# A change to a kernel

A Trainium2 kernel in raw Bass. Each change is traced through the code before it is run; then its result is given, and at the end why.

## The inputs

The reference program's inputs, by name, type and shape:

~~~text
x: float32 [4, 256, 256]
cond_2048: float32 [4, 256]
L0_cond_rms_weight: float32 [256]
L0_cond_Wk: float32 [256, 256]
L0_cond_Wo: float32 [256, 256]
L0_cond_ln_gamma: float32 [256]
L0_cond_ln_beta: float32 [256]
L0_ffn_Wr: float32 [256, 8]
L0_ffn_We: float32 [8, 256, 256]
L0_ffn_be: float32 [8, 256]
~~~

## The kernel

This version passes the check below. Parts that the changes do not touch are left out, as marked.

~~~python
from contextlib import ExitStack
import concourse.bass as bass
from concourse import mybir
P = 128
F32 = mybir.dt.float32
F32R = mybir.dt.float32r
BF16 = mybir.dt.bfloat16
U32 = mybir.dt.uint32
ALU = mybir.AluOpType
ACT = mybir.ActivationFunctionType
AX_X = mybir.AxisListType.X
class Counted:
    def __init__(self, engine, semaphore):
        self.engine, self.semaphore, self.value = engine, semaphore, 0
    def mark(self, instruction):
        instruction.then_inc(self.semaphore, 1)
        self.value = self.value + 1
        return self.value
    def link(self, instruction):
        self.engine.wait_ge(self.semaphore, self.mark(instruction))
def adaln_ffn_kernel(
    nc: bass.Bass,
# ... lines 23 to 33 left out
):
    B, S, H = x.shape
    E, _, F = We.shape
    N_BLOCKS = 8
    LAYER = 1
    EPS = 1e-6
    T = B * S // P
    C = H // P
    NB = B * N_BLOCKS
    PB = P // NB
    BP = P // B
    BANKS = E * F // 512
    EB = E // BANKS
    PAIRS = T // 2
    LO_DVE = (0, 4)
    WARM = (6, 10, 6, 3, 1)
    Q = 32
    assert C == 2 and F == 256 and BANKS == 4 and EB == 2 and T == 8
    x_v = x.rearrange("b s h -> (b s) h").rearrange("(p t) h -> p t h", t=T)
    out_v = out.rearrange("b s h -> (b s) h").rearrange("(p t) h -> p t h", t=T)
    halves = "(c p) -> c p"
    ctx = ExitStack()
    with ctx:
        def sb(name, shape, dt=F32):
            return ctx.enter_context(nc.sbuf_tensor(name, shape, dt))
        def sem(name):
            return ctx.enter_context(nc.semaphore(name))
        x_sb = sb("x_sb", [P, T, H])
        x1 = sb("x1", [P, T, H])
        out_sb = sb("out_sb", [P, T, F])
        wk_sb = sb("wk_sb", [P, C, H])
        wo_sb = sb("wo_sb", [P, C, H])
        wkT = sb("wkT", [P, C, H])
        woT = sb("woT", [P, C, H])
        vec_rows = sb("vec_rows", [4 * C, P])
        vec = sb("vec", [P, 4 * C])
        kq = sb("kq", [P, C])
        u_sb = sb("u_sb", [P, C])
        x_pair = sb("x_pair", [P, 2, 2, H])
# ... lines 73 to 87 left out
        ident = sb("ident", [P, P])
# ... lines 89 to 93 left out
        mv = sb("mv", [P, T, 2])
        v_ln = sb("v_ln", [P, T])
        y0 = sb("y0", [P, T])
        y_a = sb("y_a", [P, T])
        y_b = sb("y_b", [P, T])
        y_c = sb("y_c", [P, T])
        rstd = sb("rstd", [P, T])
        z = sb("z", [P, 2, H])
        h32 = sb("h32", [P, 2, C, P])
        h_hi = sb("h_hi", [P, 2, C, P], F32R)
        h_lo = sb("h_lo", [P, 2, C, P], F32R)
        we_sb = sb("we_sb", [P, E, C, F])
        we_hi = sb("we_hi", [P, E, C, F], F32R)
        we_lo = sb("we_lo", [P, E, C, F], F32R)
        wr_sb = sb("wr_sb", [P, C, E])
        wr_2 = sb("wr_2", [P, C, 2, E], F32R)
        be_sb = sb("be_sb", [3 * Q, F])
        be_3 = sb("be_3", [3 * Q, F], F32R)
# ... lines 112 to 124 left out
        acc = sb("acc", [P, 2, F])
        stage = sb("stage", [P, 2, 5, F])
        part = sb("part", [P, 2, 4, F])
        bank = [ctx.enter_context(nc.psum_tensor(f"bank{n}", [P, 512], F32)) for n in range(8)]
        ring = bank[0:BANKS]
        ps_zT, ps_bias, ps_small, ps_proj = bank[4], bank[5], bank[6], bank[7]
        LOGITS, GATES_T = slice(0, 2 * E), slice(P, 2 * P)
        x_in = [sem(f"x_in{i}") for i in range(PAIRS)]
        wk_in, wo_in, vec_in, wr_in, be_in = (sem("wk_in"), sem("wo_in"), sem("vec_in"), sem("wr_in"),
                                             sem("be_in"))
        affine_in = sem("affine_in")
        we_in = [sem(f"we_in{e}") for e in range(E)]
        const_ready = sem("const_ready")
        pool_done, dve_done, act_done = sem("pool_done"), sem("dve_done"), sem("act_done")
        vecT_ready, vec_ready = sem("vecT_ready"), sem("vec_ready")
        wkT_raw, wkT_ready = sem("wkT_raw"), sem("wkT_ready")
        woT_raw, woT_ready = sem("woT_raw"), sem("woT_ready")
        kq_ready, u_raw, u_ready = sem("kq_ready"), sem("u_raw"), sem("u_ready")
# ... lines 143 to 145 left out
        x1_0_ready, proj_copied, x1_ready = sem("x1_0_ready"), sem("proj_copied"), sem("x1_ready")
        h0_ready, zeros_ready, be_ready = sem("h0_ready"), sem("zeros_ready"), sem("be_ready")
# ... lines 148 to 150 left out
        var_ready, y0_ready = sem("var_ready"), sem("y0_ready")
        wr_ready, we_hi_ready, we_lo_ready, we_lo_dve = (
            sem("wr_ready"), sem("we_hi_ready"), sem("we_lo_ready"), sem("we_lo_dve"))
        z_ready, zT_ready, h_ready = sem("z_ready"), sem("zT_ready"), sem("h_ready")
        hi_ready, lo_ready = sem("hi_ready"), sem("lo_ready")
# ... lines 156 to 159 left out
        bias_ready, bias_staged = sem("bias_ready"), sem("bias_staged")
        bank_ready = [sem(f"bank_ready{n}") for n in range(BANKS)]
        bank_free = [sem(f"bank_free{n}") for n in range(BANKS)]
        part_ready, last_ready = sem("part_ready"), sem("last_ready")
        out_ready, stored = sem("out_ready"), sem("stored")
        def expert_ps(t, e):
            if isinstance(t, int) and t == T - 1 and e == E - 1:
                return ring[0], 0
            return ring[e // EB], e % EB * F
        block = ctx.enter_context(nc.Block())
        def half(vector, row):
            return vec_rows[C * row:C * (row + 1), :], vector.rearrange(halves, p=P)
        @block.sync
        def _(sp):
            for i in range(PAIRS):
                sp.dma_start(x_sb[:, 2 * i:2 * i + 2, :], x_v[:, 2 * i:2 * i + 2, :]).then_inc(x_in[i], 16)
            sp.dma_start(wo_sb[:], Wo.rearrange("(c p) h -> p c h", p=P)).then_inc(wo_in, 16)
            for e in range(E):
                sp.dma_start(we_sb[:, e], We[e].rearrange("(c p) f -> p c f", p=P)).then_inc(we_in[e], 16)
            with sp.Fori(0, PAIRS - 1) as i:
                sp.wait_ge(out_ready, 2 * i + 2)
                sp.dma_start(out_v[:, bass.ds(2 * i, 2), :], out_sb[:, bass.ds(2 * i, 2), :]).then_inc(stored, 16)
            for t in (T - 2, T - 1):
                sp.wait_ge(out_ready, t + 1)
                sp.dma_start(out_v[:, t, :], out_sb[:, t, :]).then_inc(stored, 16)
            sp.wait_ge(stored, 16 * (PAIRS + 1))
        @block.gpsimd
        def _(pool):
# ... lines 188 to 197 left out
            nc.gpsimd.affine_select(out=blk_sel[:], in_=ones[:, 0:NB], compare_op=ALU.is_ge, fill=0.0, base=0,
                                    pattern=[[-PB, NB]], channel_multiplier=1).then_inc(pool_done, 1)
            pool.wait_ge(pool_done, 2)
            nc.gpsimd.affine_select(out=blk_sel[:], in_=blk_sel[:], compare_op=ALU.is_ge, fill=0.0, base=PB - 1,
                                    pattern=[[PB, NB]], channel_multiplier=-1).then_inc(const_ready, 1)
            for row, vector in enumerate((ln_gamma, ln_beta)):
                pool.dma_start(*half(vector, row)).then_inc(affine_in, 16)
            pool.wait_ge(zeros_ready, 1)
            for q in range(3):
                pool.dma_start(be_sb[q * Q:q * Q + E, :], be).then_inc(be_in, 16)
            pool.dma_start(wr_sb[:], Wr.rearrange("(c p) e -> p c e", p=P)).then_inc(wr_in, 16)
            for e in range(E):
# ... lines 210 to 216 left out
            SUMS = 4
            def sum_up(t, s, done):
                pool.wait_ge(bank_free[1], t + 1)
                nc.gpsimd.tensor_add(part[:, s, 0], stage[:, s, 0], stage[:, s, 1]).then_inc(pool_done, 1)
                pool.wait_ge(bank_free[2], t + 1)
                pool.wait_ge(pool_done, done + 1)
                nc.gpsimd.tensor_add(part[:, s, 1], acc[:, s], part[:, s, 0]).then_inc(pool_done, 1)
                pool.wait_ge(bias_staged, t + 1)
                pool.wait_ge(pool_done, done + 2)
                nc.gpsimd.tensor_add(part[:, s, 2], stage[:, s, 2], part[:, s, 1]).then_inc(pool_done, 1)
                pool.wait_ge(bank_free[3], t + 1)
                pool.wait_ge(pool_done, done + 3)
                nc.gpsimd.tensor_add(part[:, s, 3], stage[:, s, 3], part[:, s, 2]).then_inc(pool_done, 1)
                pool.wait_ge(pool_done, done + 4)
                nc.gpsimd.tensor_add(out_sb[:, t, :], stage[:, s, 4], part[:, s, 3]).then_inc(out_ready, 1)
            with pool.Fori(0, PAIRS - 1) as i:
                sum_up(2 * i, 0, 2 + SUMS * (2 * i))
                sum_up(2 * i + 1, 1, 2 + SUMS * (2 * i + 1))
            sum_up(T - 2, 0, 2 + SUMS * (T - 2))
            pool.wait_ge(bank_free[1], T)
            nc.gpsimd.tensor_add(part[:, 1, 0], stage[:, 1, 0], stage[:, 1, 1]).then_inc(pool_done, 1)
            pool.wait_ge(bias_staged, T)
            pool.wait_ge(pool_done, 2 + SUMS * (T - 1) + 1)
            nc.gpsimd.tensor_add(part[:, 1, 1], stage[:, 1, 2], part[:, 1, 0]).then_inc(part_ready, 1)
        @block.scalar
        def _(act):
            act.dma_start(wk_sb[:], Wk.rearrange("(c p) h -> p c h", p=P)).then_inc(wk_in, 16)
            for row, vector in enumerate((rms_weight, cond[LAYER])):
                act.dma_start(*half(vector, 2 + row)).then_inc(vec_in, 16)
            nc.scalar.preload_act_table_set("natural_log_exp_and_others")
            def high_weights(e):
                act.wait_ge(we_in[e], 16)
                nc.scalar.copy(we_hi[:, e], we_sb[:, e]).then_inc(we_hi_ready, 1)
            act.wait_ge(wkT_raw, 1)
            nc.scalar.activation(wkT[:].rearrange("p c h -> p (c h)"), bank[0][:], ACT.Identity).then_inc(wkT_ready, 1)
            act.wait_ge(woT_raw, 1)
            nc.scalar.activation(woT[:].rearrange("p c h -> p (c h)"), bank[1][:], ACT.Identity).then_inc(woT_ready, 1)
            high_weights(0)
            act.wait_ge(keys_ready, 1)
            nc.scalar.activation(to_sum[:, :, 0], bank[5][:, 0:C * NB].rearrange("p (c n) -> p c n", c=C),
                                 ACT.Square).then_inc(key_sq_ready, 1)
            high_weights(1)
            act.wait_ge(key_sums_ready, 1)
            nc.scalar.activation(k_ln[:], bank[6][:, 0:NB], ACT.Ln, bias=eps[:], scale=1.0 / H).then_inc(act_done, 1)
            act.wait_ge(act_done, 1)
            nc.scalar.activation(k_rstd[:], k_ln[:], ACT.Exp, scale=-0.5).then_inc(k_rstd_ready, 1)
            high_weights(2)
            act.wait_ge(score_ready, 1)
            nc.scalar.activation(prob[:], score_c[:], ACT.Exp).then_inc(prob_ready, 1)
            for e in range(3, E):
                high_weights(e)
            def rstd_start(k, t0, t1):
                act.wait_ge(var_ready, k)
                nc.scalar.activation(v_ln[:, t0:t1], mv[:, t0:t1, 1], ACT.Ln, bias=eps[:]).then_inc(act_done, 1)
                act.wait_ge(act_done, k + 1)
                nc.scalar.activation(y0[:, t0:t1], v_ln[:, t0:t1], ACT.Exp, scale=-0.5).then_inc(y0_ready, 1)
            def scale_shift(u, s):
                act.wait_ge(zT_ready, u + 1)
                if not isinstance(u, int) or u >= 2:
                    act.wait_ge(lo_ready, u - 1)
                for c in range(C):
                    last = nc.scalar.activation(h32[:, s, c], ps_zT[:, c * P:(c + 1) * P], ACT.Identity,
                                                bias=vec[:, C + c:C + c + 1], scale=vec[:, c:c + 1])
                last.then_inc(h_ready, 1)
            def second_gate(u, s):
                act.wait_ge(top_ready, u + 1)
                nc.scalar.activation(e_2nd[:, s], top_v[:, s, 0:1], ACT.Exp, bias=top_v[:, s, 1:2],
                                     scale=-1.0).then_inc(e_ready, 1)
            def copy_gatesT(t, s):
                act.wait_ge(gatesT_raw, t + 1)
                nc.scalar.activation(gatesT[:, s], ps_small[0:3 * Q, GATES_T], ACT.Identity).then_inc(gatesT_ready, 1)
            def gated(t, s, n, k):
                act.wait_ge(bank_ready[n], t + 1)
                for j in range(EB):
                    e = EB * n + j
                    last = nc.scalar.activation(stage[:, s, k + j], ring[n][:, j * F:(j + 1) * F], ACT.Copy,
                                                scale=gates[:, s, e:e + 1])
                last.then_inc(bank_free[n], 1)
            def stage_bias(t, s):
                act.wait_ge(bias_ready, t + 1)
                nc.scalar.activation(stage[:, s, 2], ps_bias[:, 0:F], ACT.Identity).then_inc(bias_staged, 1)
            act.wait_ge(x1_0_ready, 1)
            nc.scalar.activation(proj_sb[:], ps_proj[:, 0:H], ACT.Identity).then_inc(proj_copied, 1)
            rstd_start(1, 0, 1)
            act.wait_ge(vec_ready, 1)
            act.wait_ge(zT_ready, 1)
            nc.scalar.activation(h32[:, 0, 0], ps_zT[:, 0:P], ACT.Identity, bias=vec[:, C:C + 1],
                                 scale=vec[:, 0:1]).then_inc(h_ready, 1)
            rstd_start(2, 1, 2)
            def step(t, s, last):
                if not last:
                    scale_shift(t + 1, 1 - s)
                if isinstance(t, int) and t == 0:
                    second_gate(0, 0)
                    rstd_start(3, 2, 4)
                copy_gatesT(t, s)
                if not isinstance(t, int) or t >= 2:
                    act.wait_ge(out_ready, t - 1)
                gated(t, s, 1, 0)
                if isinstance(t, int) and t == 0:
                    rstd_start(4, 4, T)
                stage_bias(t, s)
                if not last:
                    second_gate(t + 1, 1 - s)
                    gated(t, s, 3, 3)
            step(0, 0, False)
            step(1, 1, False)
            with act.Fori(1, PAIRS - 1) as i:
                step(2 * i, 0, False)
                step(2 * i + 1, 1, False)
            step(T - 2, 0, False)
            step(T - 1, 1, True)
        @block.vector
        def _(dve):
            own = Counted(dve, dve_done)
# ... lines 332 to 334 left out
            link(nc.vector.tensor_add(x_pair[:, 0], x_sb[:, 0:2], x_sb[:, 2:4]))
            dve.wait_ge(x_in[2], 16)
            link(nc.vector.tensor_add(x_pair[:, 1], x_pair[:, 0], x_sb[:, 4:6]))
            dve.wait_ge(vecT_ready, 1)
            nc.vector.tensor_copy(vec[:], bank[2][:, 0:4 * C]).then_inc(vec_ready, 1)
            dve.wait_ge(vec_ready, 1)
            nc.vector.tensor_tensor(kq[:], vec[:, 2 * C:3 * C], vec[:, 3 * C:4 * C], ALU.mult).then_inc(kq_ready, 1)
            dve.wait_ge(x_in[3], 16)
            link(nc.vector.tensor_add(x_pair[:, 0], x_pair[:, 1], x_sb[:, 6:8]))
            nc.vector.tensor_add(x_sum[:], x_pair[:, 0, 0], x_pair[:, 0, 1]).then_inc(x_sum_ready, 1)
# ... lines 345 to 350 left out
            for c in range(C):
                last = nc.vector.tensor_scalar(to_sum[:, c, 1], blkT[:, c], u_sb[:, c:c + 1], None, ALU.mult)
            last.then_inc(ub_ready, 1)
            dve.wait_ge(wr_in, 16)
            dve.wait_ge(be_in, 16 * 3)
            nc.vector.tensor_copy(wr_2[:, :, 0], wr_sb[:])
            link(nc.vector.tensor_copy(be_3[:], be_sb[:]))
            nc.vector.tensor_sub(wr_2[:, :, 1], wr_sb[:], wr_2[:, :, 0].bitcast(F32)).then_inc(wr_ready, 1)
            nc.vector.tensor_sub(be_3[Q:2 * Q], be_sb[Q:2 * Q], be_3[Q:2 * Q].bitcast(F32)).then_inc(be_ready, 1)
            def low_weights(e):
                dve.wait_ge(we_hi_ready, e + 1)
                nc.vector.tensor_sub(we_lo[:, e], we_sb[:, e], we_hi[:, e].bitcast(F32)).then_inc(we_lo_dve, 1)
            low_weights(LO_DVE[0])
            dve.wait_ge(k_rstd_ready, 1)
            link(nc.vector.tensor_tensor(score[:], bank[6][:, NB:2 * NB], k_rstd[:], ALU.mult))
            by_seq = "p (b n) -> p b n"
# ... lines 367 to 378 left out
            nc.vector.tensor_tensor(att_bc[:].rearrange("p c (b r) -> p c b r", b=B),
                                    attended[:].unsqueeze(3).to_broadcast([P, C, B, BP]),
                                    prob_rec[:].unsqueeze(1).unsqueeze(3).to_broadcast([P, C, B, BP]),
                                    ALU.mult).then_inc(att_ready, 1)
            def token_stats(tiles):
                for t in tiles:
                    last = nc.vector.bn_stats(stats[:, t], x1[:, t])
                link(last)
                for t in tiles:
                    last = nc.vector.bn_aggr(mv[:, t], stats[:, t])
                last.then_inc(var_ready, 1)
            def refine(k, t0, t1):
                ts = slice(t0, t1)
                dve.wait_ge(var_ready, k)
                dve.wait_ge(y0_ready, k)
                link(nc.vector.tensor_tensor(y_a[:, ts], y0[:, ts], y0[:, ts], ALU.mult))
                link(nc.vector.scalar_tensor_tensor(out=y_b[:, ts], in0=mv[:, ts, 1], scalar=EPS, in1=y_a[:, ts],
                                                    op0=ALU.add, op1=ALU.mult))
                link(nc.vector.tensor_scalar(y_c[:, ts], y_b[:, ts], -0.5, 1.5, ALU.mult, ALU.add))
                link(nc.vector.tensor_tensor(rstd[:, ts], y0[:, ts], y_c[:, ts], ALU.mult))
            def normalise(u, s):
                if not isinstance(u, int) or u >= 2:
                    dve.wait_ge(zT_ready, u - 1)
                nc.vector.tensor_scalar(z[:, s], x1[:, u], mv[:, u, 0:1], rstd[:, bass.ds(u, 1)],
                                        ALU.subtract, ALU.mult).then_inc(z_ready, 1)
# ... lines 404 to 438 left out
            def gated_sum(t, s, e, before, to):
                ps, at = expert_ps(t, e)
                return nc.vector.scalar_tensor_tensor(out=to, in0=ps[:, at:at + F], scalar=gates[:, s, e:e + 1],
                                                      in1=before, op0=ALU.mult, op1=ALU.add)
            def add_gated(t, s, n):
                dve.wait_ge(bank_ready[n], t + 1)
                e = EB * n
                link(gated_sum(t, s, e, x_sb[:, t] if n == 0 else acc[:, s], acc[:, s]))
                gated_sum(t, s, e + 1, acc[:, s], acc[:, s]).then_inc(bank_free[n], 1)
                dve.wait_ge(bank_free[n], t + 1)
            low_weights(LO_DVE[1])
            dve.wait_ge(proj_ready, 1)
            nc.vector.tensor_add(x1[:, 0], x_sb[:, 0], ps_proj[:, 0:H]).then_inc(x1_0_ready, 1)
            dve.wait_ge(x1_0_ready, 1)
            token_stats([0])
            dve.wait_ge(proj_copied, 1)
            link(nc.vector.tensor_add(x1[:, 1], x_sb[:, 1], proj_sb[:]))
            refine(1, 0, 1)
            normalise(0, 0)
            token_stats([1])
            dve.wait_ge(zT_ready, 1)
            nc.vector.tensor_scalar(h32[:, 0, 1], bank[5][:, 0:P], vec[:, 1:2], vec[:, C + 1:C + 2], ALU.mult,
                                    ALU.add).then_inc(h0_ready, 1)
            split(0, 0)
            refine(2, 1, 2)
            normalise(1, 1)
            def step(t, s, last):
                if isinstance(t, int) and t == 0:
                    gate(0, 0, top_two(0, 0))
                if not last:
                    split(t + 1, 1 - s)
                dve.wait_ge(gates_ready, t + 1)
                if not isinstance(t, int) or t >= 2:
                    dve.wait_ge(out_ready, t - 1)
                if isinstance(t, int) and t == 0:
                    dve.wait_ge(x1_ready, 2)
                    token_stats((2, 3))
                add_gated(t, s, 0)
                if isinstance(t, int) and t == 0:
                    refine(3, 2, 4)
                    dve.wait_ge(x1_ready, T - 2)
                    token_stats(range(4, T))
                if isinstance(t, int) and t == 1:
                    refine(4, 4, T)
                if not isinstance(t, int) or t < T - 2:
                    normalise(t + 2, s)
                add_gated(t, s, 2)
                if not last:
                    gate(t + 1, 1 - s, top_two(t + 1, 1 - s))
            step(0, 0, False)
            step(1, 1, False)
            base, STEP = own.value, 8
            with dve.Fori(1, PAIRS - 1) as i:
# ... lines 492 to 495 left out
            step(T - 2, 0, False)
            assert own.value == base + 2 * STEP * (PAIRS - 2) + STEP
            step(T - 1, 1, True)
            dve.wait_ge(part_ready, 1)
            link(nc.vector.tensor_add(acc[:, 1], acc[:, 1], part[:, 1, 1]))
            dve.wait_ge(last_ready, 1)
            link(gated_sum(T - 1, 1, E - 2, acc[:, 1], acc[:, 1]))
            dve.wait_ge(last_ready, 2)
            gated_sum(T - 1, 1, E - 1, acc[:, 1], out_sb[:, T - 1]).then_inc(out_ready, 1)
        @block.tensor
        def _(pe):
            def transpose_weights(dst, w):
                for c in range(C):
                    for k in range(C):
                        last = nc.tensor.transpose(dst[:, c * H + k * P:c * H + (k + 1) * P],
                                                   w[:, k, c * P:(c + 1) * P], ident[:])
                return last
            def keep_warm(n):
                for _ in range(n):
                    nc.tensor.matmul(ring[BANKS - 1][:], warm[:, 0:P], warm[:], start=True, stop=True)
            pe.wait_ge(warm_ready, 1)
            pe.wait_ge(const_ready, 1)
            pe.wait_ge(wk_in, 16)
            transpose_weights(bank[0], wk_sb).then_inc(wkT_raw, 1)
            keep_warm(WARM[3])
            pe.wait_ge(vec_in, 16 * 2)
            pe.wait_ge(affine_in, 16 * 2)
            nc.tensor.transpose(bank[2][:, 0:4 * C], vec_rows[:], ident[0:4 * C, 0:4 * C]).then_inc(vecT_ready, 1)
            pe.wait_ge(wo_in, 16)
            transpose_weights(bank[1], wo_sb).then_inc(woT_raw, 1)
            pe.wait_ge(kq_ready, 1)
            for c in range(C):
                for k in range(C):
                    last = nc.tensor.matmul(bank[2][:, c:c + 1], wk_sb[:, k, c * P:(c + 1) * P], kq[:, k:k + 1],
                                            start=(k == 0), stop=(k == C - 1))
            last.then_inc(u_raw, 1)
            keep_warm(WARM[4])
            pe.wait_ge(x_sum_ready, 1)
            for c in range(C):
                last = nc.tensor.matmul(bank[4][:, c * NB:(c + 1) * NB], x_sum[:, c * P:(c + 1) * P], blk_sel[:],
                                        start=True, stop=True)
            last.then_inc(blk_raw, 1)
            pe.wait_ge(blk_ready, 1)
            pe.wait_ge(wkT_ready, 1)
            for k in range(C):
                for c in range(C):
# ... lines 542 to 547 left out
                last = nc.tensor.matmul(bank[6][:, 0:2 * NB], ones[:], to_sum[:, c].rearrange("p a n -> p (a n)"),
                                        start=(c == 0), stop=(c == C - 1))
            last.then_inc(key_sums_ready, 1)
            keep_warm(WARM[0])
            pe.wait_ge(woT_ready, 1)
            pe.wait_ge(att_ready, 1)
            for c in range(C):
                last = nc.tensor.matmul(ps_proj[:, 0:H], att_bc[:, c], woT[:, c], start=(c == 0), stop=(c == C - 1))
            last.then_inc(proj_ready, 1)
            def transpose_tile(u, s):
                pe.wait_ge(z_ready, u + 1)
                for c in range(C):
                    dst = bank[5][:, 0:P] if c and isinstance(u, int) and u == 0 else ps_zT[:, c * P:(c + 1) * P]
                    last = nc.tensor.transpose(dst, z[:, s, c * P:(c + 1) * P], ident[:])
                last.then_inc(zT_ready, 1)
            TERMS = 3 * C
            ROUTES = 2 * C
            def route(u, s, k):
                c, h = k // 2, (h_hi, h_lo)[k % 2]
                if k == 0:
                    pe.wait_ge(lo_ready, u + 1)
                    if not isinstance(u, int) or u >= 1:
                        pe.wait_ge(gatesT_ready, u)
                ins = nc.tensor.matmul(ps_small[:, LOGITS], h[:, s, c], wr_2[:, c].rearrange("p a e -> p (a e)"),
                                       start=(k == 0), stop=(k == ROUTES - 1))
                if k == ROUTES - 1:
                    ins.then_inc(logits_ready, 1)
            def transpose_gates(t, s):
                pe.wait_ge(parts_ready, t + 1)
                nc.tensor.transpose(ps_small[0:3 * Q, GATES_T], gates_3[:, s], ident[:]).then_inc(gatesT_raw, 1)
            def bias(t, s):
                pe.wait_ge(gatesT_ready, t + 1)
                if not isinstance(t, int) or t >= 1:
                    pe.wait_ge(bias_staged, t)
                else:
                    pe.wait_ge(be_ready, 1)
                nc.tensor.matmul(ps_bias[:, 0:F], gatesT[:, s], be_3[:], start=True, stop=True).then_inc(bias_ready, 1)
            def experts(t, s, n, between=()):
                if not isinstance(t, int) or t >= 1:
                    pe.wait_ge(bank_free[n], t)
                else:
                    es = range(EB * (n + 1))
                    pe.wait_ge(we_lo_ready, sum(e not in LO_DVE for e in es))
                    pe.wait_ge(we_lo_dve, sum(e in LO_DVE for e in es))
                terms = [(h, w, c) for c in range(C) for h, w in ((h_hi, we_hi), (h_hi, we_lo), (h_lo, we_hi))]
                for k, (h, w, c) in enumerate(terms):
                    ins = nc.tensor.matmul(ring[n][:], h[:, s, c], w[:, EB * n:EB * (n + 1), c],
                                           start=(k == 0), stop=(k == TERMS - 1))
                    if k == TERMS - 1:
                        ins.then_inc(bank_ready[n], 1)
                    for at, issue in between:
                        if at == k:
                            issue()
            def routing(u, s, k0):
                return [(k0 + k, lambda k=k: route(u, s, k)) for k in range(ROUTES)]
            def last_experts(t, s):
                pe.wait_ge(bank_free[BANKS - 1], t)
                pe.wait_ge(bank_free[0], t + 1)
                for e in (E - 2, E - 1):
                    ps, at = expert_ps(t, e)
                    terms = [(h, w, c) for c in range(C) for h, w in ((h_hi, we_hi), (h_hi, we_lo), (h_lo, we_hi))]
                    for k, (h, w, c) in enumerate(terms):
                        ins = nc.tensor.matmul(ps[:, at:at + F], h[:, s, c], w[:, e, c],
                                               start=(k == 0), stop=(k == TERMS - 1))
                    ins.then_inc(last_ready, 1)
            def step(t, s, last):
                first = isinstance(t, int) and t == 0
                next_tile = (2, lambda: transpose_tile(t + 1, 1 - s))
                turn_gates = (3, lambda: transpose_gates(t, s))
                if first:
                    for k in range(ROUTES):
                        route(0, 0, k)
                    experts(0, 0, 0, [next_tile])
                    experts(0, 0, 1)
                    experts(0, 0, 2, [turn_gates])
                    experts(0, 0, 3, routing(1, 1, 0) + [(TERMS - 1, lambda: bias(0, 0))])
                elif last:
                    experts(t, s, 0)
                    experts(t, s, 1, [turn_gates])
                    experts(t, s, 2, [(2, lambda: bias(t, s))])
                    last_experts(t, s)
                else:
                    experts(t, s, 0, [next_tile])
                    experts(t, s, 1, [turn_gates])
                    experts(t, s, 2, routing(t + 1, 1 - s, 1))
                    experts(t, s, 3, [(1, lambda: bias(t, s))])
            keep_warm(WARM[1])
            transpose_tile(0, 0)
            pe.wait_ge(wr_ready, 1)
            keep_warm(WARM[2])
            pe.wait_ge(lo_ready, 1)
            step(0, 0, False)
            step(1, 1, False)
            with pe.Fori(1, PAIRS - 1) as i:
# ... lines 642 to 645 left out
_INS = ['x', 'cond_2048', 'L0_cond_rms_weight', 'L0_cond_Wk', 'L0_cond_Wo', 'L0_cond_ln_gamma', 'L0_cond_ln_beta',
        'L0_ffn_Wr', 'L0_ffn_We', 'L0_ffn_be']
_OUTS = [((4, 256, 256), 'float32')]
def kernel(**inputs):
# ... lines 650 to 655 left out
    for name in _INS:
        a = _np.ascontiguousarray(inputs[name])
        arrays[f"in_{name}_dram"] = a
        args.append(nc.dram_tensor(f"in_{name}_dram", a.shape, _mybir.dt.from_np(a.dtype), kind="ExternalInput").ap())
    for i, (shape, dtype) in enumerate(_OUTS):
        dt = _mybir.dt.from_np(_np.dtype(dtype))
        args.append(nc.dram_tensor(f"out_{i}_dram", shape, dt, kind="ExternalOutput").ap())
# ... lines 663 to 667 left out
~~~

## The check

Each version is built for the chip and then run in the instruction-level simulator with its race detector on. The run must end, and the outputs must be finite and agree with the reference within bounds. A version can fail by a data race, a semaphore race, a deadlock, NaN or inf, wrong values, a read of memory that it has not written, or a refusal by the build. The simulator fills memory that was never written with NaN and refuses most reads of bytes that still belong to an earlier tile.

## Change 1, to the kernel above

~~~diff
--- before.py
+++ after.py
@@ -45,8 +45,8 @@
     BANKS = E * F // 512
     EB = E // BANKS
     PAIRS = T // 2
-    LO_DVE = (0, 4)
-    WARM = (6, 10, 6, 3, 1)
+    LO_DVE = (0,)
+    WARM = (6, 10, 4, 3, 1)
     Q = 32
     assert C == 2 and F == 256 and BANKS == 4 and EB == 2 and T == 8
     x_v = x.rearrange("b s h -> (b s) h").rearrange("(p t) h -> p t h", t=T)
@@ -65,8 +65,10 @@
         wo_sb = sb("wo_sb", [P, C, H])
         wkT = sb("wkT", [P, C, H])
         woT = sb("woT", [P, C, H])
-        vec_rows = sb("vec_rows", [4 * C, P])
-        vec = sb("vec", [P, 4 * C])
+        key_rows = sb("key_rows", [2 * C, P])
+        key_vec = sb("key_vec", [P, 2 * C])
+        affine_rows = sb("affine_rows", [2 * C, P])
+        affine = sb("affine", [P, 2 * C])
         kq = sb("kq", [P, C])
         u_sb = sb("u_sb", [P, C])
         x_pair = sb("x_pair", [P, 2, 2, H])
@@ -94,9 +96,9 @@
         mv = sb("mv", [P, T, 2])
         v_ln = sb("v_ln", [P, T])
         y0 = sb("y0", [P, T])
+        v_half = sb("v_half", [P, T])
         y_a = sb("y_a", [P, T])
         y_b = sb("y_b", [P, T])
-        y_c = sb("y_c", [P, T])
         rstd = sb("rstd", [P, T])
         z = sb("z", [P, 2, H])
         h32 = sb("h32", [P, 2, C, P])
@@ -130,13 +132,14 @@
         ps_zT, ps_bias, ps_small, ps_proj = bank[4], bank[5], bank[6], bank[7]
         LOGITS, GATES_T = slice(0, 2 * E), slice(P, 2 * P)
         x_in = [sem(f"x_in{i}") for i in range(PAIRS)]
-        wk_in, wo_in, vec_in, wr_in, be_in = (sem("wk_in"), sem("wo_in"), sem("vec_in"), sem("wr_in"),
+        wk_in, wo_in, key_in, wr_in, be_in = (sem("wk_in"), sem("wo_in"), sem("key_in"), sem("wr_in"),
                                              sem("be_in"))
         affine_in = sem("affine_in")
         we_in = [sem(f"we_in{e}") for e in range(E)]
         const_ready = sem("const_ready")
         pool_done, dve_done, act_done = sem("pool_done"), sem("dve_done"), sem("act_done")
-        vecT_ready, vec_ready = sem("vecT_ready"), sem("vec_ready")
+        key_vec_raw, key_vec_ready = sem("key_vec_raw"), sem("key_vec_ready")
+        affine_raw, affine_ready = sem("affine_raw"), sem("affine_ready")
         wkT_raw, wkT_ready = sem("wkT_raw"), sem("wkT_ready")
         woT_raw, woT_ready = sem("woT_raw"), sem("woT_ready")
         kq_ready, u_raw, u_ready = sem("kq_ready"), sem("u_raw"), sem("u_ready")
@@ -160,15 +163,15 @@
         bias_ready, bias_staged = sem("bias_ready"), sem("bias_staged")
         bank_ready = [sem(f"bank_ready{n}") for n in range(BANKS)]
         bank_free = [sem(f"bank_free{n}") for n in range(BANKS)]
-        part_ready, last_ready = sem("part_ready"), sem("last_ready")
+        last_ready, last_summed = sem("last_ready"), sem("last_summed")
         out_ready, stored = sem("out_ready"), sem("stored")
         def expert_ps(t, e):
             if isinstance(t, int) and t == T - 1 and e == E - 1:
                 return ring[0], 0
             return ring[e // EB], e % EB * F
         block = ctx.enter_context(nc.Block())
-        def half(vector, row):
-            return vec_rows[C * row:C * (row + 1), :], vector.rearrange(halves, p=P)
+        def half(rows, vector, k):
+            return rows[C * k:C * (k + 1), :], vector.rearrange(halves, p=P)
         @block.sync
         def _(sp):
             for i in range(PAIRS):
@@ -179,8 +182,8 @@
             with sp.Fori(0, PAIRS - 1) as i:
                 sp.wait_ge(out_ready, 2 * i + 2)
                 sp.dma_start(out_v[:, bass.ds(2 * i, 2), :], out_sb[:, bass.ds(2 * i, 2), :]).then_inc(stored, 16)
-            for t in (T - 2, T - 1):
-                sp.wait_ge(out_ready, t + 1)
+            for t, summed, count in ((T - 2, out_ready, T - 1), (T - 1, last_summed, 1)):
+                sp.wait_ge(summed, count)
                 sp.dma_start(out_v[:, t, :], out_sb[:, t, :]).then_inc(stored, 16)
             sp.wait_ge(stored, 16 * (PAIRS + 1))
         @block.gpsimd
@@ -201,7 +204,7 @@
             nc.gpsimd.affine_select(out=blk_sel[:], in_=blk_sel[:], compare_op=ALU.is_ge, fill=0.0, base=PB - 1,
                                     pattern=[[PB, NB]], channel_multiplier=-1).then_inc(const_ready, 1)
             for row, vector in enumerate((ln_gamma, ln_beta)):
-                pool.dma_start(*half(vector, row)).then_inc(affine_in, 16)
+                pool.dma_start(*half(affine_rows, vector, row)).then_inc(affine_in, 16)
             pool.wait_ge(zeros_ready, 1)
             for q in range(3):
                 pool.dma_start(be_sb[q * Q:q * Q + E, :], be).then_inc(be_in, 16)
@@ -233,34 +236,29 @@
                 sum_up(2 * i, 0, 2 + SUMS * (2 * i))
                 sum_up(2 * i + 1, 1, 2 + SUMS * (2 * i + 1))
             sum_up(T - 2, 0, 2 + SUMS * (T - 2))
-            pool.wait_ge(bank_free[1], T)
-            nc.gpsimd.tensor_add(part[:, 1, 0], stage[:, 1, 0], stage[:, 1, 1]).then_inc(pool_done, 1)
-            pool.wait_ge(bias_staged, T)
-            pool.wait_ge(pool_done, 2 + SUMS * (T - 1) + 1)
-            nc.gpsimd.tensor_add(part[:, 1, 1], stage[:, 1, 2], part[:, 1, 0]).then_inc(part_ready, 1)
         @block.scalar
         def _(act):
             act.dma_start(wk_sb[:], Wk.rearrange("(c p) h -> p c h", p=P)).then_inc(wk_in, 16)
             for row, vector in enumerate((rms_weight, cond[LAYER])):
-                act.dma_start(*half(vector, 2 + row)).then_inc(vec_in, 16)
+                act.dma_start(*half(key_rows, vector, row)).then_inc(key_in, 16)
             nc.scalar.preload_act_table_set("natural_log_exp_and_others")
             def high_weights(e):
                 act.wait_ge(we_in[e], 16)
                 nc.scalar.copy(we_hi[:, e], we_sb[:, e]).then_inc(we_hi_ready, 1)
             act.wait_ge(wkT_raw, 1)
             nc.scalar.activation(wkT[:].rearrange("p c h -> p (c h)"), bank[0][:], ACT.Identity).then_inc(wkT_ready, 1)
-            act.wait_ge(woT_raw, 1)
-            nc.scalar.activation(woT[:].rearrange("p c h -> p (c h)"), bank[1][:], ACT.Identity).then_inc(woT_ready, 1)
             high_weights(0)
+            high_weights(1)
+            high_weights(2)
             act.wait_ge(keys_ready, 1)
             nc.scalar.activation(to_sum[:, :, 0], bank[5][:, 0:C * NB].rearrange("p (c n) -> p c n", c=C),
                                  ACT.Square).then_inc(key_sq_ready, 1)
-            high_weights(1)
             act.wait_ge(key_sums_ready, 1)
             nc.scalar.activation(k_ln[:], bank[6][:, 0:NB], ACT.Ln, bias=eps[:], scale=1.0 / H).then_inc(act_done, 1)
             act.wait_ge(act_done, 1)
             nc.scalar.activation(k_rstd[:], k_ln[:], ACT.Exp, scale=-0.5).then_inc(k_rstd_ready, 1)
-            high_weights(2)
+            act.wait_ge(woT_raw, 1)
+            nc.scalar.activation(woT[:].rearrange("p c h -> p (c h)"), bank[1][:], ACT.Identity).then_inc(woT_ready, 1)
             act.wait_ge(score_ready, 1)
             nc.scalar.activation(prob[:], score_c[:], ACT.Exp).then_inc(prob_ready, 1)
             for e in range(3, E):
@@ -276,7 +274,7 @@
                     act.wait_ge(lo_ready, u - 1)
                 for c in range(C):
                     last = nc.scalar.activation(h32[:, s, c], ps_zT[:, c * P:(c + 1) * P], ACT.Identity,
-                                                bias=vec[:, C + c:C + c + 1], scale=vec[:, c:c + 1])
+                                                bias=affine[:, C + c:C + c + 1], scale=affine[:, c:c + 1])
                 last.then_inc(h_ready, 1)
             def second_gate(u, s):
                 act.wait_ge(top_ready, u + 1)
@@ -298,34 +296,33 @@
             act.wait_ge(x1_0_ready, 1)
             nc.scalar.activation(proj_sb[:], ps_proj[:, 0:H], ACT.Identity).then_inc(proj_copied, 1)
             rstd_start(1, 0, 1)
-            act.wait_ge(vec_ready, 1)
+            act.wait_ge(affine_ready, 1)
             act.wait_ge(zT_ready, 1)
-            nc.scalar.activation(h32[:, 0, 0], ps_zT[:, 0:P], ACT.Identity, bias=vec[:, C:C + 1],
-                                 scale=vec[:, 0:1]).then_inc(h_ready, 1)
+            nc.scalar.activation(h32[:, 0, 0], ps_zT[:, 0:P], ACT.Identity, bias=affine[:, C:C + 1],
+                                 scale=affine[:, 0:1]).then_inc(h_ready, 1)
             rstd_start(2, 1, 2)
-            def step(t, s, last):
-                if not last:
-                    scale_shift(t + 1, 1 - s)
+            def step(t, s):
+                scale_shift(t + 1, 1 - s)
                 if isinstance(t, int) and t == 0:
                     second_gate(0, 0)
+                copy_gatesT(t, s)
+                if isinstance(t, int) and t == 0:
                     rstd_start(3, 2, 4)
-                copy_gatesT(t, s)
                 if not isinstance(t, int) or t >= 2:
                     act.wait_ge(out_ready, t - 1)
                 gated(t, s, 1, 0)
-                if isinstance(t, int) and t == 0:
+                if isinstance(t, int) and t == 1:
                     rstd_start(4, 4, T)
                 stage_bias(t, s)
-                if not last:
-                    second_gate(t + 1, 1 - s)
-                    gated(t, s, 3, 3)
-            step(0, 0, False)
-            step(1, 1, False)
+                second_gate(t + 1, 1 - s)
+                gated(t, s, 3, 3)
+            step(0, 0)
+            step(1, 1)
             with act.Fori(1, PAIRS - 1) as i:
-                step(2 * i, 0, False)
-                step(2 * i + 1, 1, False)
-            step(T - 2, 0, False)
-            step(T - 1, 1, True)
+                step(2 * i, 0)
+                step(2 * i + 1, 1)
+            step(T - 2, 0)
+            copy_gatesT(T - 1, 1)
         @block.vector
         def _(dve):
             own = Counted(dve, dve_done)
@@ -335,10 +332,10 @@
             link(nc.vector.tensor_add(x_pair[:, 0], x_sb[:, 0:2], x_sb[:, 2:4]))
             dve.wait_ge(x_in[2], 16)
             link(nc.vector.tensor_add(x_pair[:, 1], x_pair[:, 0], x_sb[:, 4:6]))
-            dve.wait_ge(vecT_ready, 1)
-            nc.vector.tensor_copy(vec[:], bank[2][:, 0:4 * C]).then_inc(vec_ready, 1)
-            dve.wait_ge(vec_ready, 1)
-            nc.vector.tensor_tensor(kq[:], vec[:, 2 * C:3 * C], vec[:, 3 * C:4 * C], ALU.mult).then_inc(kq_ready, 1)
+            dve.wait_ge(key_vec_raw, 1)
+            nc.vector.tensor_copy(key_vec[:], bank[2][:, 0:2 * C]).then_inc(key_vec_ready, 1)
+            dve.wait_ge(key_vec_ready, 1)
+            nc.vector.tensor_tensor(kq[:], key_vec[:, 0:C], key_vec[:, C:2 * C], ALU.mult).then_inc(kq_ready, 1)
             dve.wait_ge(x_in[3], 16)
             link(nc.vector.tensor_add(x_pair[:, 0], x_pair[:, 1], x_sb[:, 6:8]))
             nc.vector.tensor_add(x_sum[:], x_pair[:, 0, 0], x_pair[:, 0, 1]).then_inc(x_sum_ready, 1)
@@ -351,16 +348,13 @@
             for c in range(C):
                 last = nc.vector.tensor_scalar(to_sum[:, c, 1], blkT[:, c], u_sb[:, c:c + 1], None, ALU.mult)
             last.then_inc(ub_ready, 1)
-            dve.wait_ge(wr_in, 16)
-            dve.wait_ge(be_in, 16 * 3)
-            nc.vector.tensor_copy(wr_2[:, :, 0], wr_sb[:])
-            link(nc.vector.tensor_copy(be_3[:], be_sb[:]))
-            nc.vector.tensor_sub(wr_2[:, :, 1], wr_sb[:], wr_2[:, :, 0].bitcast(F32)).then_inc(wr_ready, 1)
-            nc.vector.tensor_sub(be_3[Q:2 * Q], be_sb[Q:2 * Q], be_3[Q:2 * Q].bitcast(F32)).then_inc(be_ready, 1)
+            dve.wait_ge(affine_raw, 1)
+            nc.vector.tensor_copy(affine[:], bank[7][:, 0:2 * C]).then_inc(affine_ready, 1)
             def low_weights(e):
                 dve.wait_ge(we_hi_ready, e + 1)
                 nc.vector.tensor_sub(we_lo[:, e], we_sb[:, e], we_hi[:, e].bitcast(F32)).then_inc(we_lo_dve, 1)
-            low_weights(LO_DVE[0])
+            for e in LO_DVE:
+                low_weights(e)
             dve.wait_ge(k_rstd_ready, 1)
             link(nc.vector.tensor_tensor(score[:], bank[6][:, NB:2 * NB], k_rstd[:], ALU.mult))
             by_seq = "p (b n) -> p b n"
@@ -380,22 +374,23 @@
                                     attended[:].unsqueeze(3).to_broadcast([P, C, B, BP]),
                                     prob_rec[:].unsqueeze(1).unsqueeze(3).to_broadcast([P, C, B, BP]),
                                     ALU.mult).then_inc(att_ready, 1)
-            def token_stats(tiles):
+            def token_stats(k, tiles):
                 for t in tiles:
                     last = nc.vector.bn_stats(stats[:, t], x1[:, t])
                 link(last)
                 for t in tiles:
                     last = nc.vector.bn_aggr(mv[:, t], stats[:, t])
                 last.then_inc(var_ready, 1)
+                ts = slice(tiles[0], tiles[-1] + 1)
+                dve.wait_ge(var_ready, k)
+                mark(nc.vector.tensor_scalar(v_half[:, ts], mv[:, ts, 1], EPS, -0.5, ALU.add, ALU.mult))
             def refine(k, t0, t1):
                 ts = slice(t0, t1)
-                dve.wait_ge(var_ready, k)
                 dve.wait_ge(y0_ready, k)
                 link(nc.vector.tensor_tensor(y_a[:, ts], y0[:, ts], y0[:, ts], ALU.mult))
-                link(nc.vector.scalar_tensor_tensor(out=y_b[:, ts], in0=mv[:, ts, 1], scalar=EPS, in1=y_a[:, ts],
+                link(nc.vector.tensor_tensor(y_b[:, ts], v_half[:, ts], y_a[:, ts], ALU.mult))
+                link(nc.vector.scalar_tensor_tensor(out=rstd[:, ts], in0=y_b[:, ts], scalar=1.5, in1=y0[:, ts],
                                                     op0=ALU.add, op1=ALU.mult))
-                link(nc.vector.tensor_scalar(y_c[:, ts], y_b[:, ts], -0.5, 1.5, ALU.mult, ALU.add))
-                link(nc.vector.tensor_tensor(rstd[:, ts], y0[:, ts], y_c[:, ts], ALU.mult))
             def normalise(u, s):
                 if not isinstance(u, int) or u >= 2:
                     dve.wait_ge(zT_ready, u - 1)
@@ -446,18 +441,23 @@
                 link(gated_sum(t, s, e, x_sb[:, t] if n == 0 else acc[:, s], acc[:, s]))
                 gated_sum(t, s, e + 1, acc[:, s], acc[:, s]).then_inc(bank_free[n], 1)
                 dve.wait_ge(bank_free[n], t + 1)
-            low_weights(LO_DVE[1])
+            dve.wait_ge(wr_in, 16)
+            dve.wait_ge(be_in, 16 * 3)
+            nc.vector.tensor_copy(wr_2[:, :, 0], wr_sb[:])
+            link(nc.vector.tensor_copy(be_3[:], be_sb[:]))
+            nc.vector.tensor_sub(wr_2[:, :, 1], wr_sb[:], wr_2[:, :, 0].bitcast(F32)).then_inc(wr_ready, 1)
+            nc.vector.tensor_sub(be_3[Q:2 * Q], be_sb[Q:2 * Q], be_3[Q:2 * Q].bitcast(F32)).then_inc(be_ready, 1)
             dve.wait_ge(proj_ready, 1)
             nc.vector.tensor_add(x1[:, 0], x_sb[:, 0], ps_proj[:, 0:H]).then_inc(x1_0_ready, 1)
             dve.wait_ge(x1_0_ready, 1)
-            token_stats([0])
+            token_stats(1, [0])
             dve.wait_ge(proj_copied, 1)
             link(nc.vector.tensor_add(x1[:, 1], x_sb[:, 1], proj_sb[:]))
             refine(1, 0, 1)
             normalise(0, 0)
-            token_stats([1])
+            token_stats(2, [1])
             dve.wait_ge(zT_ready, 1)
-            nc.vector.tensor_scalar(h32[:, 0, 1], bank[5][:, 0:P], vec[:, 1:2], vec[:, C + 1:C + 2], ALU.mult,
+            nc.vector.tensor_scalar(h32[:, 0, 1], bank[5][:, 0:P], affine[:, 1:2], affine[:, C + 1:C + 2], ALU.mult,
                                     ALU.add).then_inc(h0_ready, 1)
             split(0, 0)
             refine(2, 1, 2)
@@ -472,19 +472,24 @@
                     dve.wait_ge(out_ready, t - 1)
                 if isinstance(t, int) and t == 0:
                     dve.wait_ge(x1_ready, 2)
-                    token_stats((2, 3))
+                    token_stats(3, (2, 3))
+                if isinstance(t, int) and t == 1:
+                    dve.wait_ge(x1_ready, T - 2)
+                    token_stats(4, range(4, T))
                 add_gated(t, s, 0)
                 if isinstance(t, int) and t == 0:
                     refine(3, 2, 4)
-                    dve.wait_ge(x1_ready, T - 2)
-                    token_stats(range(4, T))
-                if isinstance(t, int) and t == 1:
-                    refine(4, 4, T)
                 if not isinstance(t, int) or t < T - 2:
                     normalise(t + 2, s)
+                if last:
+                    add_gated(t, s, 1)
+                    dve.wait_ge(bias_ready, T)
+                    link(nc.vector.tensor_add(acc[:, s], acc[:, s], ps_bias[:, 0:F]))
                 add_gated(t, s, 2)
                 if not last:
                     gate(t + 1, 1 - s, top_two(t + 1, 1 - s))
+                if isinstance(t, int) and t == 1:
+                    refine(4, 4, T)
             step(0, 0, False)
             step(1, 1, False)
             base, STEP = own.value, 8
@@ -496,12 +501,10 @@
             step(T - 2, 0, False)
             assert own.value == base + 2 * STEP * (PAIRS - 2) + STEP
             step(T - 1, 1, True)
-            dve.wait_ge(part_ready, 1)
-            link(nc.vector.tensor_add(acc[:, 1], acc[:, 1], part[:, 1, 1]))
             dve.wait_ge(last_ready, 1)
             link(gated_sum(T - 1, 1, E - 2, acc[:, 1], acc[:, 1]))
             dve.wait_ge(last_ready, 2)
-            gated_sum(T - 1, 1, E - 1, acc[:, 1], out_sb[:, T - 1]).then_inc(out_ready, 1)
+            gated_sum(T - 1, 1, E - 1, acc[:, 1], out_sb[:, T - 1]).then_inc(last_summed, 1)
         @block.tensor
         def _(pe):
             def transpose_weights(dst, w):
@@ -518,23 +521,23 @@
             pe.wait_ge(wk_in, 16)
             transpose_weights(bank[0], wk_sb).then_inc(wkT_raw, 1)
             keep_warm(WARM[3])
-            pe.wait_ge(vec_in, 16 * 2)
-            pe.wait_ge(affine_in, 16 * 2)
-            nc.tensor.transpose(bank[2][:, 0:4 * C], vec_rows[:], ident[0:4 * C, 0:4 * C]).then_inc(vecT_ready, 1)
-            pe.wait_ge(wo_in, 16)
-            transpose_weights(bank[1], wo_sb).then_inc(woT_raw, 1)
+            pe.wait_ge(key_in, 16 * 2)
+            nc.tensor.transpose(bank[2][:, 0:2 * C], key_rows[:], ident[0:2 * C, 0:2 * C]).then_inc(key_vec_raw, 1)
+            keep_warm(WARM[4])
             pe.wait_ge(kq_ready, 1)
             for c in range(C):
                 for k in range(C):
                     last = nc.tensor.matmul(bank[2][:, c:c + 1], wk_sb[:, k, c * P:(c + 1) * P], kq[:, k:k + 1],
                                             start=(k == 0), stop=(k == C - 1))
             last.then_inc(u_raw, 1)
-            keep_warm(WARM[4])
             pe.wait_ge(x_sum_ready, 1)
             for c in range(C):
                 last = nc.tensor.matmul(bank[4][:, c * NB:(c + 1) * NB], x_sum[:, c * P:(c + 1) * P], blk_sel[:],
                                         start=True, stop=True)
             last.then_inc(blk_raw, 1)
+            pe.wait_ge(affine_in, 16 * 2)
+            nc.tensor.transpose(bank[7][:, 0:2 * C], affine_rows[:],
+                                ident[0:2 * C, 0:2 * C]).then_inc(affine_raw, 1)
             pe.wait_ge(blk_ready, 1)
             pe.wait_ge(wkT_ready, 1)
             for k in range(C):
@@ -548,6 +551,8 @@
                 last = nc.tensor.matmul(bank[6][:, 0:2 * NB], ones[:], to_sum[:, c].rearrange("p a n -> p (a n)"),
                                         start=(c == 0), stop=(c == C - 1))
             last.then_inc(key_sums_ready, 1)
+            pe.wait_ge(wo_in, 16)
+            transpose_weights(bank[1], wo_sb).then_inc(woT_raw, 1)
             keep_warm(WARM[0])
             pe.wait_ge(woT_ready, 1)
             pe.wait_ge(att_ready, 1)
@@ -563,11 +568,13 @@
             TERMS = 3 * C
             ROUTES = 2 * C
             def route(u, s, k):
-                c, h = k // 2, (h_hi, h_lo)[k % 2]
+                c, h = k % C, (h_hi, h_lo)[k // C]
                 if k == 0:
-                    pe.wait_ge(lo_ready, u + 1)
+                    pe.wait_ge(hi_ready, u + 1)
                     if not isinstance(u, int) or u >= 1:
                         pe.wait_ge(gatesT_ready, u)
+                if k == C:
+                    pe.wait_ge(lo_ready, u + 1)
                 ins = nc.tensor.matmul(ps_small[:, LOGITS], h[:, s, c], wr_2[:, c].rearrange("p a e -> p (a e)"),
                                        start=(k == 0), stop=(k == ROUTES - 1))
                 if k == ROUTES - 1:
@@ -582,6 +589,9 @@
                 else:
                     pe.wait_ge(be_ready, 1)
                 nc.tensor.matmul(ps_bias[:, 0:F], gatesT[:, s], be_3[:], start=True, stop=True).then_inc(bias_ready, 1)
+            def terms_of(first=False):
+                terms = [(h, w, c) for c in range(C) for h, w in ((h_hi, we_hi), (h_hi, we_lo), (h_lo, we_hi))]
+                return sorted(terms, key=lambda term: term[0] is h_lo) if first else terms
             def experts(t, s, n, between=()):
                 if not isinstance(t, int) or t >= 1:
                     pe.wait_ge(bank_free[n], t)
@@ -589,8 +599,7 @@
                     es = range(EB * (n + 1))
                     pe.wait_ge(we_lo_ready, sum(e not in LO_DVE for e in es))
                     pe.wait_ge(we_lo_dve, sum(e in LO_DVE for e in es))
-                terms = [(h, w, c) for c in range(C) for h, w in ((h_hi, we_hi), (h_hi, we_lo), (h_lo, we_hi))]
-                for k, (h, w, c) in enumerate(terms):
+                for k, (h, w, c) in enumerate(terms_of(isinstance(t, int) and t == 0 and n == 0)):
                     ins = nc.tensor.matmul(ring[n][:], h[:, s, c], w[:, EB * n:EB * (n + 1), c],
                                            start=(k == 0), stop=(k == TERMS - 1))
                     if k == TERMS - 1:
@@ -605,8 +614,7 @@
                 pe.wait_ge(bank_free[0], t + 1)
                 for e in (E - 2, E - 1):
                     ps, at = expert_ps(t, e)
-                    terms = [(h, w, c) for c in range(C) for h, w in ((h_hi, we_hi), (h_hi, we_lo), (h_lo, we_hi))]
-                    for k, (h, w, c) in enumerate(terms):
+                    for k, (h, w, c) in enumerate(terms_of()):
                         ins = nc.tensor.matmul(ps[:, at:at + F], h[:, s, c], w[:, e, c],
                                                start=(k == 0), stop=(k == TERMS - 1))
                     ins.then_inc(last_ready, 1)
@@ -615,9 +623,10 @@
                 next_tile = (2, lambda: transpose_tile(t + 1, 1 - s))
                 turn_gates = (3, lambda: transpose_gates(t, s))
                 if first:
-                    for k in range(ROUTES):
+                    for k in range(C):
                         route(0, 0, k)
-                    experts(0, 0, 0, [next_tile])
+                    low_routes = [(2 * C - 1, lambda k=k: route(0, 0, k)) for k in range(C, ROUTES)]
+                    experts(0, 0, 0, low_routes + [(TERMS - 1, lambda: transpose_tile(1, 1))])
                     experts(0, 0, 1)
                     experts(0, 0, 2, [turn_gates])
                     experts(0, 0, 3, routing(1, 1, 0) + [(TERMS - 1, lambda: bias(0, 0))])
@@ -635,7 +644,6 @@
             transpose_tile(0, 0)
             pe.wait_ge(wr_ready, 1)
             keep_warm(WARM[2])
-            pe.wait_ge(lo_ready, 1)
             step(0, 0, False)
             step(1, 1, False)
             with pe.Fori(1, PAIRS - 1) as i:
~~~

### Trace

1. The diff, in order.
- Constants: `LO_DVE` becomes `(0,)`; `WARM[2]` goes from 6 to 4.
- Buffers: `vec_rows`/`vec` split into `key_rows`/`key_vec` and `affine_rows`/`affine`; `y_c` goes, `v_half` comes.
- Semaphores: `key_in`, `key_vec_raw/ready`, `affine_raw/ready`, `last_summed` come; `part_ready` and the `vec` ones go.
- SP: last store waits `last_summed`.
- Pool: last-tile sums removed.
- ACT: weight copies and `woT` copy reordered; `rstd_start(3)` and `(4)` later; last tile only `copy_gatesT`.
- DVE: `affine` copy from bank 7; `wr_2`/`be_3` split later; `v_half` in `token_stats`; last tile adds bank 1 and bias itself.
- PE: two small transposes, `woT` transposes later, `route` order and waits, tile 0 terms sorted, `lo_ready` wait before `step` removed.

2. Key vectors. `half` fills `key_rows` 0:2 and 2:4; `key_in >= 32` covers both DMAs. The transpose takes [4,128] with `ident[0:4, 0:4]` to bank 2 columns 0:4. `key_vec[:, 0:C]` is rms and `[:, C:2*C]` is cond, so `kq` is unchanged. PE next writes bank 2 after `kq_ready`, which follows the copy. Closed.

3. Does bank 7 lose `affine` to `ps_proj`? PE transposes into `bank[7][:, 0:2 * C]` after `affine_in >= 32`; DVE waits `affine_raw` and copies. PE writes `ps_proj` only after `att_ready`, incremented by a later DVE instruction; the Trainium skill's PSUM page calls the VectorE queue strict FIFO. That FIFO is not a data fence for a reader on the same queue, but linked instructions such as `link(... score ...)` stand between the copy and both `att_ready` and DVE's own read of `affine`. ACT waits `affine_ready`. Columns 0:2 gamma and 2:4 beta match `scale=affine[:, c:c + 1]` and `bias=affine[:, C + c:...]`.

4. Start-up cycles? ACT runs `wkT_raw`, weights 0 to 2, `keys_ready`, `key_sums_ready`, `k_rstd`, then `woT_raw`. PE issues `woT` transposes after `key_sums_ready`, and waits `woT_ready` before projection. DVE gets to `score` on `k_rstd_ready`, needing nothing of `woT`. DVE's wait on `affine_raw` comes after `ub_ready`, and PE's affine transpose precedes its wait on `blk_ready`, so neither blocks the other. Pool issues the affine DMAs before its wait on `zeros_ready`. Bank 1 is rewritten by `experts(0,0,1)` only after PE waited `woT_ready`. No cycle.

5. Low weights. For bank 0, `es` is 0,1: `we_lo_ready >= 1`, `we_lo_dve >= 1`; for bank 3, 7 and 1. DVE supplies one. Pool's share lies in left-out lines 210 to 216, which are partly unseen; expert 4 must now be counted there.

6. Moved `wr_2`/`be_3` code: its waits travel with it, and `link` on `be_3` precedes both subtractions. PE still waits `wr_ready` before the first route and `be_ready` in `bias(0,0)`. DVE reaches it without needing anything PE issues after those waits. Closed.

7. `v_half` is only marked, not waited on. Can `y_b` read it early? `mark` raises the counter; `link` on `y_a` then waits for the cumulative count, which includes it. `v_half` itself reads `mv` after `var_ready >= k`, calls being k = 1,2,3,4 in order; that wait also covers `normalise`. The bare name `mark` is bound in unseen lines, as `link` is. Algebra: `v_half = -0.5(v+EPS)`, `rstd = (v_half*y0*y0 + 1.5)*y0`, the old Newton step. `range(4, T)` gives slice 4:8.

8. Moved statistics. ACT's `act_done` waits stay 2,3,4,5. Step 0: `rstd_start(3)` follows `copy_gatesT(0)`, which needs PE's `gatesT_raw` from `experts(0,0,2)`; that needs parts from gate 0, issued before DVE's `refine(3)`. Step 1: DVE does `token_stats(4)` before its `add_gated`; ACT does `rstd_start(4)` after bank 1; DVE `refine(4)` closes step 1. Tile 3 uses refine 3; tile 4 is normalised in step 2, after refine 4. Acyclic. Its links fall before `base = own.value`, so the assert on `STEP` sees unchanged ordinary steps.

9. Routes. k=0,1,2,3 now gives (c0,hi),(c1,hi),(c0,lo),(c1,lo): all four terms, with start at 0 and stop at 3. `hi_ready >= u+1` guards the first pair, `lo_ready >= u+1` the second. In tile 0 the sorted expert terms have four `h_hi` terms at 0 to 3, then two `h_lo` terms; `low_routes` run at position 3, so their `lo_ready` wait precedes the first `h_lo` term. Does removing the outer wait expose a read? Only if `hi_ready` rises before both halves of `h_hi`; `split` is left out and cannot be checked. Interleaving touches bank 6 and ring 0, different banks, so neither group's start flag clears the other's bits.

10. `transpose_tile(1, 1)` at position 5 overwrites bank 4. ACT read tile 0 there, then ran `rstd_start(2)`; DVE's `refine(2)` waits `y0_ready >= 2` before `normalise(1,1)` gives `z_ready` 2. Ordered. DVE reaches that without logits, and `gate(0)` receives logits from the routes before this wait. Later tiles: `experts(1,1,0)` comes after `routing(1,1,0)` with its `lo_ready >= 2`; a middle tile 4 is routed in step 3 with `hi_ready >= 5` and `lo_ready >= 5`.

11. Last tile, t=7. DVE waits `out_ready >= 6`, so Pool has finished tile 5 in `acc` slot 1. It sums bank 0, then bank 1 via experts 2,3 (`bank_ready[1] >= 8`), then `bias_ready >= 8`, then bank 2. PE issues bias inside `experts(7,1,2)`, needing `gatesT_ready >= 8` from ACT's remaining `copy_gatesT` and `bias_staged >= 7`, the tile 6 copy. So ACT's old read of bank 5 is done before the write. The bias add has one PSUM input and one SBUF input, legal on VectorE.

12. `bank_free[1]` now has two incrementing engines. ACT makes seven; PE waits for 7 before filling bank 1 for tile 7, and DVE's eighth follows `bank_ready[1] >= 8`. Pool waits only up to 7, reached by ACT's increments. No ambiguous wait.

13. End: `last_experts` waits `bank_free[3] >= 7` and `bank_free[0] >= 8`, both supplied. Experts 6 and 7 finish on DVE, writing `out_sb[:, 7]` and `last_summed`. Pool alone raises `out_ready`, to 7, which SP awaits for tile 6. Stores: 3 + 2 = 5, 80 = 16*(4+1).

14. Weighing: every printed wait is supplied and every moved access is ordered. Riskiest is PE's early read of `h_hi`, closed in print by `pe.wait_ge(hi_ready, u + 1)`, with its increment in unseen `split`. The bank 7 reuse is closed by `pe.wait_ge(att_ready, 1)`. The forecast is a pass.

Verdict before the run: it passes the check (chance of passing: 84 in 100).

### Result

The version passed the check.

## Why change 1 passed

A near version failed with a semaphore race:

~~~text
SemaphoreRace: DVE (I-841) increments semaphore 182:out_ready from 7 to 8 and is not ordered after SP (I-85)'s wait for it >= 7, which can be met by Pool (I-213) (incremented it to 7) and also by this update: on hardware the wait may pass after either.
~~~

From that version to this one:

~~~diff
--- before.py
+++ after.py
@@ -164,5 +164,5 @@
         bank_ready = [sem(f"bank_ready{n}") for n in range(BANKS)]
         bank_free = [sem(f"bank_free{n}") for n in range(BANKS)]
-        last_ready = sem("last_ready")
+        last_ready, last_summed = sem("last_ready"), sem("last_summed")
         out_ready, stored = sem("out_ready"), sem("stored")
         def expert_ps(t, e):
@@ -183,6 +183,6 @@
                 sp.wait_ge(out_ready, 2 * i + 2)
                 sp.dma_start(out_v[:, bass.ds(2 * i, 2), :], out_sb[:, bass.ds(2 * i, 2), :]).then_inc(stored, 16)
-            for t in (T - 2, T - 1):
-                sp.wait_ge(out_ready, t + 1)
+            for t, summed, count in ((T - 2, out_ready, T - 1), (T - 1, last_summed, 1)):
+                sp.wait_ge(summed, count)
                 sp.dma_start(out_v[:, t, :], out_sb[:, t, :]).then_inc(stored, 16)
             sp.wait_ge(stored, 16 * (PAIRS + 1))
@@ -505,5 +505,5 @@
             link(gated_sum(T - 1, 1, E - 2, acc[:, 1], acc[:, 1]))
             dve.wait_ge(last_ready, 2)
-            gated_sum(T - 1, 1, E - 1, acc[:, 1], out_sb[:, T - 1]).then_inc(out_ready, 1)
+            gated_sum(T - 1, 1, E - 1, acc[:, 1], out_sb[:, T - 1]).then_inc(last_summed, 1)
         @block.tensor
         def _(pe):
~~~

The easiest place to break was the end of the last tile. The change removes Pool's last-tile sums, the block that ended in `part_ready`, so the final DVE sum no longer follows anything Pool does after tile 5. Pool's tile 6 sum raises `out_ready` to 7, and DVE finishes tile 7 independently.

In the near version DVE's last `gated_sum` also incremented `out_ready`, while SP waited for 7 on it before storing tile 6. The message names exactly this: the wait for >= 7 "can be met by Pool (I-213) (incremented it to 7) and also by this update". If DVE's increment came before Pool's, SP would store `out_sb[:, 6]` before Pool had written it.

`.then_inc(last_summed, 1)` and the pair `(T - 2, out_ready, T - 1), (T - 1, last_summed, 1)` keep it right: `out_ready` has Pool as its only writer, reaching 7, and `last_summed` has DVE as its only writer, reaching 1. The rule behind the message: an increment that a `>=` wait did not count, and that could stand in for one it counted, must be ordered after that wait or after the increments that the wait counted.

In the first kernel DVE also raised `out_ready` to 8. There DVE first waited `part_ready`, raised by Pool; that put Pool's tile 6 work earlier, a likely reason it passed.

On a chip. No chip run of this version is shown, and a pass in the simulator leaves that open.

The trace in hindsight. The forecast was right. Step 13 decides it: "Pool alone raises `out_ready`, to 7, which SP awaits for tile 6", with the last store on `last_summed`; 3 + 2 stores and 80 recount correctly. Step 14 ranks PE's early read of `h_hi` as the riskiest place, mentions the bank 7 reuse beside it, and does not name the split of `out_ready`, nor the removed `part_ready` order that made it necessary. Step 12 asked the two-engine question of `bank_free[1]` and answered it soundly: seven from ACT, the eighth from DVE after `bank_ready[1] >= 8`. Steps 5, 7 and 9 left points to unseen lines: Pool's weight share, the name `mark`, and `split`'s `hi_ready`. The pass settles these for the simulator only.

To carry over. When a change removes one engine's last block and the handshake it fed, check whether a semaphore that two engines increment was ordered only by that handshake, and whether a wait can now be met by the wrong engine's increment.
